# A change to a kernel

A Trainium2 kernel in raw Bass. Each change is traced through the code before it is run; then its result is given, and at the end why.

## The inputs

From the reference program:

~~~python
kernel_name = 'mk_perceiver_d2_seqx_r4_ae4c87'
~~~

The reference program's inputs, by name, type and shape:

~~~text
x: float32 [32, 64, 256]
ctx_1024: float32 [32, 256, 256]
mask_1x1xSxS2_ik1: int32 [1, 1, 64, 256]
L0_xattn_ln1_g: float32 [256]
L0_xattn_ln1_b: float32 [256]
L0_xattn_ln2_g: float32 [256]
L0_xattn_ln2_b: float32 [256]
L0_xattn_Wq: float32 [256, 1024]
L0_xattn_Wkv: float32 [256, 2048]
L0_xattn_Wo: float32 [1024, 256]
L0_attn_Wq: float32 [256, 256]
L0_attn_bq: float32 [256]
L0_attn_Wk: float32 [256, 256]
L0_attn_bk: float32 [256]
L0_attn_Wv: float32 [256, 256]
L0_attn_bv: float32 [256]
L0_attn_gamma: float32 [256]
L0_attn_beta: float32 [256]
L0_ffn_w_gate: int32 [768, 256]
L0_ffn_w_up: int32 [768, 256]
L0_ffn_w_down: int32 [256, 768]
L1_xattn_Wq: float32 [256, 256]
L1_xattn_bq: float32 [256]
L1_xattn_Wk: float32 [256, 256]
L1_xattn_bk: float32 [256]
L1_xattn_Wv: float32 [256, 256]
L1_xattn_bv: float32 [256]
L1_xattn_Wo: float32 [256, 256]
L1_xattn_bo: float32 [256]
L1_attn_ln_w: float32 [256]
L1_attn_ln_b: float32 [256]
L1_attn_Wi: float32 [64, 256]
L1_attn_bi: float32 [64]
L1_attn_Wf: float32 [64, 256]
L1_attn_bf: float32 [64]
L1_attn_Wz: float32 [64, 256]
L1_attn_bz: float32 [64]
L1_attn_Wo: float32 [64, 256]
L1_attn_bo: float32 [64]
L1_attn_Wp: float32 [256, 64]
L1_attn_bp: float32 [256]
L1_ffn_Wr: float32 [256, 8]
L1_ffn_br: float32 [8]
L1_ffn_W1: float32 [8, 256, 1024]
L1_ffn_b1: float32 [8, 1024]
L1_ffn_W2: float32 [8, 1024, 256]
L1_ffn_b2: float32 [8, 256]
~~~

## The kernel

This version passes the check below. Parts that the changes do not touch are left out, as marked.

~~~python
from contextlib import ExitStack
import concourse.bass as bass
from concourse import mybir
F32 = mybir.dt.float32
F32R = mybir.dt.float32r
I32 = mybir.dt.int32
ALU = mybir.AluOpType
ACT = mybir.ActivationFunctionType
AX = mybir.AxisListType
P = 128
D = 256
KD = D // P
B = 32
S = 64
S2 = 256
T = B * S
NT = T // P
# ... lines 18 to 27 left out
class Tools:
    def __init__(self, nc, ctx, stage):
        self.nc, self.ctx, self.stage = nc, ctx, stage
    def sb(self, name, shape, dt=F32):
        return self.ctx.enter_context(self.nc.sbuf_tensor(f"{self.stage}_{name}", shape, dt))
# ... lines 33 to 44 left out
    mm = None
# ... lines 46 to 50 left out
class TileStats:
# ... lines 52 to 68 left out
    def close(self, dve, c):
# ... lines 70 to 73 left out
        dve.tensor_tensor(tmp[:, 0, :], raw[:, :, 1], raw[:, :, 4], ALU.add).then_inc(self.stats, 1)
        dve.tensor_tensor(tmp[:, 1, :], raw[:, :, 1], raw[:, :, 4], ALU.subtract).then_inc(self.stats, 1)
        dve.tensor_tensor(tmp[:, 2, :], raw[:, :, 2], raw[:, :, 5], ALU.add).then_inc(self.stats, 1)
# ... lines 77 to 79 left out
        dve.tensor_scalar(tmp[:, 4, :], tmp[:, 2, :], self.gain / D, self.bias, ALU.mult, ALU.add).then_inc(self.stats, 1)
        dve.wait_ge(self.stats, base + 6)
        dve.scalar_tensor_tensor(out=self.vareps[:, at], in0=tmp[:, 3, :], scalar=0.25 * self.gain, in1=tmp[:, 4, :],
                                 op0=ALU.mult, op1=ALU.add).then_inc(self.stats, 1)
# ... lines 84 to 120 left out
class RightSide:
    def __init__(self, nc, ctx):
        self.nc, self.ctx = nc, ctx
    def sb(self, name, shape, dt=F32):
        return self.ctx.enter_context(self.nc.sbuf_tensor(f"right_{name}", shape, dt, side="right"))
def linear_feed(nc, k, x_sb, banks, w):
# ... lines 127 to 129 left out
    with ExitStack() as ctx:
# ... lines 131 to 191 left out
        def _(pool):
# ... lines 193 to 203 left out
            def add_beta(c):
                pool.wait_ge(l_xn, PER * (c + 1))
                at = slice(c * PER, (c + 1) * PER)
                pool.tensor_tensor(x_sb[:, at, :], x_sb[:, at, :], beta[:, :].unsqueeze(1).to_broadcast([P, PER, D]),
                                   ALU.add).then_inc(x_beta, 1)
# ... lines 209 to 234 left out
        def _(pe):
# ... lines 236 to 260 left out
            def states(t):
# ... lines 262 to 269 left out
                for b in range(2):
                    for m in range(KD):
                        mm = pe.matmul(st_bank[b][:, m * (P + 1):(m + 1) * (P + 1)],
                                       kk[b * S:(b + 1) * S, t % 2, m * P:(m + 1) * P],
                                       vext[b * S:(b + 1) * S, t % 2, m, :], start=True, stop=True)
                mm.then_inc(state_psum, 1)
            def contexts(t):
# ... lines 277 to 279 left out
                for b in range(2):
                    for m in range(KD):
                        at = t % PER * P + b * S
                        mm = pe.matmul(ctx_bank[b * S:(b + 1) * S, m * (P + 8):(m + 1) * (P + 8)],
                                       qt[:, t // PER % 2, m, at:at + S], kvm[:, t % 2, b, m, :], start=True, stop=True)
# ... lines 285 to 352 left out
        def _(act):
            def rows_apply(c):
                if c == Ahead.CHUNKS:
                    act.wait_ge(l_shift, 1)
                for i in range(PER):
                    t = PER * c + i
                    act.activation(xn[:, c % 2, i, :], x_sb[:, t, :], ACT.Identity, bias=shift_l[:, t:t + 1],
# ... lines 360 to 376 left out
            def ffn_apply(c):
                act.wait_ge(f_shift, c + 1)
                act.wait_ge(x_lin, PER * (c + 1))
                for i in range(PER):
                    t = PER * c + i
                    act.activation(fn[:, i, :], x_sb[:, t, :], ACT.Identity, bias=shift_f[:, t:t + 1],
# ... lines 383 to 430 left out
        def _(dve):
            def keys_values(t):
# ... lines 433 to 436 left out
                dve.tensor_tensor(kpre[:, t % 2, :], kv_bank[:, 0:D], bkv[:, 0:D], ALU.add).then_inc(k_pre, 1)
                dve.tensor_tensor(vext[:, t % 2, :, 0:P],
                                  kv_bank[:, D:2 * D].rearrange("p (m n) -> p m n", m=KD),
                                  bkv[:, D:2 * D].rearrange("p (m n) -> p m n", m=KD), ALU.add).then_inc(v_ready, 1)
# ... lines 441 to 451 left out
            def contexts(t):
# ... lines 453 to 465 left out
                dve.tensor_tensor(y[:, t % PER, :], ctxn[:, t % 2, :], xn[:, t // PER % 2, t % PER, :],
                                  ALU.add).then_inc(y_ready, 1)
# ... lines 468 to 470 left out
            def scale_rows(c):
                dve.wait_ge(norm_y.rstd_ready, c + 1)
                dve.wait_ge(x_beta, c + 1)
                for i in range(PER + 2):
# ... lines 475 to 478 left out
                    if 1 <= i <= PER:
                        dve.wait_ge(scaled, t)
                        dve.scalar_tensor_tensor(out=x_sb[:, t - 1, :], in0=y[:, i - 1, :], scalar=norm_y.rstd[:, t - 1:t],
                                                 in1=x_sb[:, t - 1, :], op0=ALU.mult, op1=ALU.add).then_inc(x_lin, 1)
                    if i >= 2:
                        dve.wait_ge(x_lin, t - 1)
                        norm_f.row(dve, x_sb[:, t - 2, :], t - 2)
                norm_f.close(dve, c)
            def rows_stats(c):
                for i in range(PER):
                    norm_l.row(dve, x_sb[:, PER * c + i, :], PER * c + i)
# ... lines 490 to 503 left out
            def residual(c, i):
                n = PER * c + i
                dve.wait_ge(down_psum, n + 1)
                dve.tensor_tensor(x_sb[:, n, :], x_sb[:, n, :], down_bank[n % 2][:, 0:D], ALU.add).then_inc(x_done, 1)
            def near_rows(c):
                dve.wait_ge(x_done, PER * (c + 1))
                for i in range(PER):
                    near.norm.row(dve, x_sb[:, PER * c + i, :], PER * c + i)
# ... lines 512 to 584 left out
def decoder(nc, k, x_sb, banks, w, out):
    HD, R = 16, 4
# ... lines 587 to 594 left out
    HALF_B = B // 2
    with ExitStack() as ctx:
# ... lines 597 to 608 left out
        with ExitStack() as inner:
            q_bd = Tools(nc, inner, "q").sb("bd", [P, B, KD, 2, S])
# ... lines 611 to 629 left out
        with ExitStack() as inner:
# ... lines 631 to 633 left out
            wo = att.sb("wo", [P, KD, D])
# ... lines 635 to 639 left out
            vz = att.sb("vz", [P, 2, 2, KD, R, 2 * W32])
            ones = att.sb("ones", [P, 2 * W32])
            mark = att.sb("mark", [P, 4])
            sc = att.sb("sc", [P, KD, R, S2])
            low = att.sb("low", [P, KD, R])
            p = att.sb("p", [P, KD, R, S2])
            pt = att.sb("pt", [P, KD, R, 2, P])
            rden = att.sb("rden", [P, KD * S])
            ot = att.sb("ot", [P, 2, KD, P])
# ... lines 649 to 664 left out
            return (lo if a else hi)[par][:, 1].rearrange("p (f n) -> p f n", f=NF)
        loads, consts, pre = sem("loads"), sem("consts"), sem("pre")
        a_xn, a_psum, a_xt = sem("a_xn"), sem("a_psum"), sem("a_xt")
        q_psum, q_act, q_dve = sem("q_psum"), sem("q_act"), sem("q_dve")
        ctx_in, c_hi, c_lo = [sem("ctx_in0"), sem("ctx_in1")], sem("c_hi"), sem("c_lo")
        k_psum, k_done, v_psum, v_done = sem("k_psum"), sem("k_done"), sem("v_psum"), sem("v_done")
        s_psum, s_low, p_ready, pt_psum, pt_done = sem("s_psum"), sem("s_low"), sem("p_ready"), sem("pt_psum"), sem("pt_done")
        o_psum, o_rec, o_read, w_psum, x_att = sem("o_psum"), sem("o_rec"), sem("o_read"), sem("w_psum"), sem("x_att")
        x_bo = sem("x_bo")
        late_loads, side_psum, b_cols, wr_split = sem("late_loads"), sem("side_psum"), sem("b_cols"), sem("wr_split")
        r_const = sem("r_const")
        r_xn, r_xt, r_gate, r_zo, r_out = sem("r_xn"), sem("r_xt"), sem("r_gate"), sem("r_zo"), sem("r_out")
        r_step, r_pre, r_exp, r_cell, r_tanh, r_h, x_bp = (sem(n) for n in
                                                           ("r_step", "r_pre", "r_exp", "r_cell", "r_tanh", "r_h", "x_bp"))
        m_xn, m_hi, m_lo = sem("m_xn"), sem("m_hi"), sem("m_lo")
        w_in, e_hi, e_lo = [sem("w_in0"), sem("w_in1")], sem("e_hi"), sem("e_lo")
        e_high, router_psum, gates_ready, b2_in = sem("e_high"), sem("router_psum"), sem("gates_ready"), sem("b2_in")
        h_psum, h_hi, h_f, h_lo = sem("h_psum"), sem("h_hi"), sem("h_f"), sem("h_lo")
        y_psum, y_read, x_step, x_done, stored = sem("y_psum"), sem("y_read"), sem("x_step"), sem("x_done"), sem("stored")
        proj_bank, s_bank, pt_bank, o_bank = banks[0], banks[2:6], banks[6:8], banks[1]
        h_bank, y_bank, router_bank = banks[2:4], banks[4:8], banks[0]
        s_q = -1.0 / HD ** 0.5
        in_slot = {}
        for c in range(NCH):
            for kind, first in (("rt", 11), ("rg", 13), ("ro", 17), ("mt", 23)):
                for j in range(2):
                    if 8 * c + first + j < B:
                        in_slot[8 * c + first + j] = (kind, c, j)
        in_step = {0: ("mt", 1, 1), 2: ("ro", 2, 0), 3: ("ro", 2, 1), 6: ("rt", 3, 0), 7: ("rt", 3, 1), 8: ("rg", 3, 0),
                   9: ("rg", 3, 1), 11: ("mt", 2, 0), 12: ("mt", 2, 1), 15: ("ro", 3, 0), 16: ("ro", 3, 1), 20: ("mt", 3, 0),
# ... lines 695 to 700 stand in the diff
            return {"rt": (r_xt, 2 * c + j + 1), "rg": ((r_gate, r_zo)[j], 2 * c + 2), "ro": (r_out, 2 * c + j + 1),
                    "mt": (m_lo, 2 * c + j + 1)}[kind]
        block = ctx.enter_context(nc.Block())
        @block.sync
        def _(sp):
            keys = rows(w["ctx_turned"])
            def context(i):
                if i >= 3:
                    sp.wait_ge(c_lo, i - 2)
                sp.dma_start(ctx_raw[:, i % 2], keys[:, :, i * 2 * S2:(i + 1) * 2 * S2]).then_inc(ctx_in[i % 2], 16)
            sp.dma_start(wo[:, :, :], rows(w["L1_xattn_Wo"])).then_inc(loads, 16)
            for half in range(2):
                sp.dma_start(mask_i[half * S:(half + 1) * S, :], w["mask_1x1xSxS2_ik1"]).then_inc(loads, 16)
            for t in range(2):
                sp.dma_start(bv[:, t, :], everywhere(w["L1_xattn_bv"])).then_inc(loads, 16)
            sp.dma_start(bo[:, :], everywhere(w["L1_xattn_bo"])).then_inc(loads, 16)
            with nc.allow_non_contiguous_dma(reason="vectors as columns"):
                sp.dma_start(lnw[:, :], column(w["L1_attn_ln_w"])).then_inc(late_loads, 16)
                sp.dma_start(lnb[:, :], column(w["L1_attn_ln_b"])).then_inc(late_loads, 16)
                sp.dma_start(wr[:, :, :], rows(w["L1_ffn_Wr"])).then_inc(late_loads, 16)
                for g, n in enumerate("ifzo"):
                    for half in range(2):
                        sp.dma_start(gate_bias[half * N:(half + 1) * N, g:g + 1],
                                     w[f"L1_attn_b{n}"].rearrange("(p a) -> p a", a=1)).then_inc(late_loads, 16)
            for g, n in enumerate("ifzo"):
                sp.dma_start(wg[:, :, g, :], rows(w[f"L1_attn_W{n}"])).then_inc(late_loads, 16)
            for half in range(2):
                sp.dma_start(wp[half * N:(half + 1) * N, :], w["L1_attn_Wp"]).then_inc(late_loads, 16)
            sp.dma_start(bp[:, :], everywhere(w["L1_attn_bp"])).then_inc(late_loads, 16)
            sp.dma_start(br[:, :], everywhere(w["L1_ffn_br"])).then_inc(late_loads, 16)
            sp.dma_start(b1r[:, :], w["L1_ffn_b1"].rearrange("e (f p) -> (e f) p", p=P)).then_inc(late_loads, 16)
            def load_weights(e):
                par = e % 2
                if e == 1:
                    sp.wait_ge(s_psum, B)
# ... lines 736 to 750 left out
            for c in range(NCH):
                sp.wait_ge(x_done, 4 * c + 4)
                sp.dma_start(out.rearrange("(t p) d -> p t d", p=P)[:, 4 * c:4 * c + 4, :],
                             x_sb[:, 4 * c:4 * c + 4, :]).then_inc(stored, 16)
# ... lines 755 to 762 left out
        def _(pool):
# ... lines 764 to 778 left out
            def output_bias(t):
                pool.wait_ge(r_xn, t + 1)
                pool.tensor_tensor(x_sb[:, t, :], x_sb[:, t, :], bp[:, :], ALU.add).then_inc(x_bp, 1)
# ... lines 782 to 787 left out
            for b in range(B):
# ... lines 789 to 801 left out
                    norm_r.power(pool, 3)
                if 3 <= g < 7:
                    output_bias(12 + g - 3)
                if g == 7:
                    norm_m.power(pool, 2)
                if g == 17:
                    norm_m.power(pool, 3)
        @block.tensor
        def _(pe):
            def turn_rows(c):
                for i in range(4):
                    t = 4 * c + i
                    pe.wait_ge(a_xn, t + 1)
                    if t >= 4:
                        pe.wait_ge(a_xt, t - 3)
                    for kd in range(KD):
                        mm = pe.transpose(banks[4 + i][:, kd * P:(kd + 1) * P], xn_a(t)[:, kd * P:(kd + 1) * P], k.ident[:, :])
                    mm.then_inc(a_psum, 1)
            def queries(c):
                pe.wait_ge(a_xt, 4 * c + 4)
                for m in range(KD):
                    if c >= 1:
                        pe.wait_ge((q_act, q_dve)[m], c)
                    for kd in range(KD):
                        mm = pe.matmul(s_bank[m][:, :], wq[:, kd, m * P:(m + 1) * P], xt_a(c)[:, kd, :],
                                       start=kd == 0, stop=kd == KD - 1)
                    mm.then_inc(q_psum, 1)
            def keys_proj(b):
                i, half = b // 2, b % 2
                if i >= 1:
# ... lines 832 to 839 stand in the diff
                mm.then_inc(k_psum, 1)
            def values_proj(b):
                i, half = b // 2, b % 2
                pe.wait_ge(k_done, b + 1)
                for t in range(2):
                    at = half * S2 + t * P
                    mm = product3(pe, proj_bank[:, t * D:(t + 1) * D], lambda a, kd: ctx_t[:, i % 2, a, kd, at:at + P],
                                  lambda a, kd: wv[:, a, kd, :])
                mm.then_inc(v_psum, 1)
            def energies(b):
                pe.wait_ge(k_done, b + 1)
                if b >= 1:
                    pe.wait_ge(s_low, 8 * b)
                for m in range(KD):
                    for r in range(R):
                        rows_r = slice(r * W32, (r + 1) * W32)
                        mm = pe.matmul(s_bank[r][:, m * S2:(m + 1) * S2], q_bd[rows_r, b, m].rearrange("p h q -> p (h q)"),
                                       kt[rows_r, b % 2, m, :], start=True, stop=True)
                mm.then_inc(s_psum, 1)
            def turn(b, m):
                for half in range(2):
                    pe.wait_ge(p_ready, 8 * b + 4 * m + 2 * half + 2)
                    if 2 * b + m >= 1:
                        pe.wait_ge(pt_done, 2 * (2 * b + m) - 1 + half)
                    if m == 1 and half == 1 and b in in_slot:
                        pe.wait_ge(*read_out(*in_slot[b]))
                    for n in range(2):
                        for t in range(2):
                            mm = pe.transpose(pt_bank[half][:, (2 * n + t) * P:(2 * n + t + 1) * P],
                                              p[:, m, 2 * half + n, t * P:(t + 1) * P], k.ident[:, :])
                    mm.then_inc(pt_psum, 1)
            def weigh(b, m):
                pe.wait_ge(pt_done, 2 * (2 * b + m) + 2)
                if m == 0:
# ... lines 874 to 879 stand in the diff
                            of = ones[:, par * W32:(par + 1) * W32] if what else vz[:, b % 2, t, m, r, par * W32:(par + 1) * W32]
                            mm = pe.matmul(o_bank[r * W32:(r + 1) * W32, (2 * what + m) * S:(2 * what + m + 1) * S], of,
                                           pt[:, m, r, t, par * S:(par + 1) * S], start=n == 0, stop=n == 3)
                if m == 1:
# ... lines 884 to 892 stand in the diff
                side = side_of(kind, c, j)
                if n >= 1:
                    pe.wait_ge(*read_out(*side_order[n - 1]))
                if kind in ("rt", "mt"):
                    pe.wait_ge(r_xn if kind == "rt" else m_xn, 4 * c + 2 * j + 2)
                    for i in range(2):
                        for kd in range(KD):
                            mm = pe.transpose(side[:, (2 * kd + i) * P:(2 * kd + i + 1) * P],
                                              (xn_r if kind == "rt" else xn_m)[:, 2 * j + i, kd * P:(kd + 1) * P], k.ident[:, :])
                if kind == "rg":
                    pe.wait_ge(r_xt, 2 * c + 2)
                    for g in range(2):
                        for half in range(2):
                            for kd in range(KD):
                                mm = pe.matmul(side[half * N:(half + 1) * N, g * SEG:(g + 1) * SEG], wg[:, kd, 2 * j + g, :],
                                               xt_r[:, kd, half * SEG:(half + 1) * SEG], start=kd == 0, stop=kd == KD - 1)
                if kind == "ro":
                    pe.wait_ge(r_h, c + 1)
                    for i in range(2):
                        mm = pe.matmul(side[:, i * D:(i + 1) * D], d1[j * N:(j + 1) * N, i * P:(i + 1) * P],
                                       wp[j * N:(j + 1) * N, :], start=True, stop=True)
                mm.then_inc(side_psum, 1)
            def hidden(e, n):
                c, at = n // NF, n % NF
                if n == 0:
                    pe.wait_ge(e_lo, 4 if e == 0 else 2 + 2 * e + 1)
                if e == 0 and at == 0:
                    pe.wait_ge(m_lo, 2 * c + 2)
                step = STEPS * e + n
                if step >= 2:
# ... lines 923 to 944 left out
            def router(c):
                pe.wait_ge(wr_split, 2)
                if c == 0:
                    pe.wait_ge(x_att, NT)
                for t in range(4 * c, 4 * c + 4):
                    mm = product3(pe, router_bank[:, t * E:(t + 1) * E], lambda a, kd: xt[:, c, a, kd, t % 4 * P:(t % 4 + 1) * P],
                                  lambda a, kd: wrs[:, a, kd, :])
                mm.then_inc(router_psum, 1)
            keys_proj(0)
            turn_rows(0)
            turn_rows(1)
            queries(0)
            values_proj(0)
            turn_rows(2)
            queries(1)
            turn_rows(3)
            queries(2)
            queries(3)
            pe.wait_ge(late_loads, 16 * 20)
            pe.wait_ge(a_xt, NT)
            pe.transpose(banks[7][:, 0:E * NF], b1r[:, :], k.ident[0:E * NF, 0:E * NF]).then_inc(side_psum, 1)
            pe.wait_ge(q_act, NCH)
            pe.wait_ge(q_dve, NCH)
            pe.wait_ge(b_cols, 1)
            pe.wait_ge(loads, 96)
            for b in range(B):
                energies(b)
                if b >= 1:
                    turn(b - 1, 1)
# ... lines 974 to 979 stand in the diff
                    values_proj(b + 1)
# ... lines 981 to 991 stand in the diff
                hidden(e, n % STEPS)
                if n == 1:
                    project_output(NT - 1)
                output((n - 1) // STEPS, (n - 1) % STEPS)
                if n - 1 in in_step:
                    if n == 1:
                        pe.wait_ge(o_read, B)
                    side_step(*in_step[n - 1])
                if n in (17, 18, 19, 26):
                    router((17, 18, 19, 26).index(n))
            output(E - 1, STEPS - 1)
        @block.scalar
        def _(act):
            def rows_turned(c):
                for i in range(4):
                    act.wait_ge(a_psum, 4 * c + i + 1)
                    act.copy(xt_a(c)[:, :, i * P:(i + 1) * P],
                             banks[4 + i][:, 0:D].rearrange("p (k n) -> p k n", k=KD)).then_inc(a_xt, 1)
            def queries(c):
                act.wait_ge(q_psum, KD * c + 1)
                for par in range(2):
                    ins = act.activation(q_bd[:, 8 * c:8 * c + 8, 0, par, :],
                                         s_bank[0][:, :].rearrange("p (b q) -> p b q", q=S), ACT.Identity,
                                         bias=q_bias[:, par, 0:1], scale=q_scale[:, par:par + 1])
                ins.then_inc(q_act, 1)
            def keys_proj(b):
                act.wait_ge(k_psum, b + 1)
                for m in range(KD):
                    ins = act.activation(kt[:, b % 2, m, :], proj_bank[:, m * S2:(m + 1) * S2], ACT.Identity,
# ... lines 1021 to 1088 left out
            for b in range(B):
# ... lines 1090 to 1094 left out
                for r in range(1, R):
                    weights_of(b, 0, r)
                if b + 1 < B:
                    keys_proj(b + 1)
                turn(b, 0)
                for r in range(R):
# ... lines 1101 to 1109 left out
            turn(B - 1, 1)
# ... lines 1111 to 1124 left out
        def _(dve):
# ... lines 1126 to 1132 left out
            def rows_stats(c):
                for t in range(4 * c, 4 * c + 4):
                    norm_a.row(dve, x_sb[:, t, :], t)
                norm_a.close(dve, c)
            def rows_apply(c):
                if c == Near.CHUNKS:
                    dve.wait_ge(norm_a.rstd_ready, 1)
                for t in range(4 * c, 4 * c + 4):
                    norm_a.apply(dve, xn_a(t), x_sb[:, t, :], t).then_inc(a_xn, 1)
            def queries(c):
                dve.wait_ge(q_psum, KD * c + 2)
                for par in range(2):
                    ins = dve.tensor_scalar(q_bd[:, 8 * c:8 * c + 8, 1, par, :],
                                            s_bank[1][:, :].rearrange("p (b q) -> p b q", q=S), q_scale[:, par:par + 1],
                                            q_bias[:, par, 1:2], ALU.mult, ALU.add)
                ins.then_inc(q_dve, 1)
            def values_proj(b):
                dve.wait_ge(v_psum, b + 1)
                if b >= 2:
                    dve.wait_ge(o_psum, b - 1)
                to = vz[:, b % 2].rearrange("p t m r e -> p (t m r e)").rearrange("p (u e) -> p u e", e=2 * W32)
                src = proj_bank[:, :].rearrange("p (u h e) -> p u h e", h=2, e=HD)
                bias = bv[:, :, :].rearrange("p t (u h e) -> p (t u) h e", h=2, e=HD)
                for par in range(2):
                    at = par * (W32 + HD)
                    ins = dve.tensor_tensor(to[:, :, at:at + HD], src[:, :, par, :], bias[:, :, par, :], ALU.add)
                ins.then_inc(v_done, 1)
            def lowest(b, m, first, last):
                dve.wait_ge(s_psum, b + 1)
                if b >= 1:
                    dve.wait_ge(p_ready, 8 * (b - 1) + 4 * m + last)
                at = 2 * m + first // 2
                dve.memset(mark[:, at:at + 1], 0.0)
                for r in range(first, last):
                    dve.tensor_tensor_reduce(sc[:, m, r, :], s_bank[r][:, m * S2:(m + 1) * S2], mask[:, :], 1.0, 3e38, ALU.add,
                                             ALU.min, low[:, m, r:r + 1]).then_inc(s_low, 1)
            def normalise(b):
                dve.wait_ge(o_psum, b + 1)
                i, half = b // 2, b % 2
                if i >= 2:
                    dve.wait_ge(w_psum, i - 1)
                dve.reciprocal(rden[:, :], o_bank[:, KD * S:2 * KD * S]).then_inc(o_rec, 1)
                dve.wait_ge(o_rec, b + 1)
                dve.tensor_tensor(ot[:, i % 2, :, half * S:(half + 1) * S], o_bank[:, 0:KD * S].rearrange("p (m q) -> p m q", q=S),
                                  rden[:, :].rearrange("p (m q) -> p m q", q=S), ALU.mult).then_inc(o_read, 1)
            def add_bias(i):
                dve.tensor_tensor(x_sb[:, i, :], x_sb[:, i, :], bo[:, :], ALU.add).then_inc(x_bo, 1)
# ... lines 1180 to 1186 stand in the diff
            def cell_apply(c):
                dve.wait_ge(norm_r.rstd_ready, c + 1)
                if c >= 1:
                    dve.wait_ge(r_xt, 2 * c)
                for i in range(4):
                    norm_r.apply(dve, xn_r[:, i, :], x_sb[:, 4 * c + i, :], 4 * c + i).then_inc(r_xn, 1)
            def cell_rows_high(c):
                dve.wait_ge(r_gate, 2 * c + 2)
                s.give(dve.tensor_scalar(li, li, -20.0, None, ALU.max))
                s.give(dve.tensor_scalar(lf, lf, -20.0, None, ALU.max))
                dve.wait_ge(s.sem, s.n)
                s.give(dve.tensor_copy(d1, li))
                dve.wait_ge(s.sem, s.n)
            def cell_run(c):
                seg = lambda v: v.rearrange("p (g s) -> p g s", s=S)
                s.give(dve.tensor_tensor(seg(d1)[:, :, 0:1], seg(li)[:, :, 0:1], seg(lf)[:, :, 0:1], ALU.max))
                dve.wait_ge(s.sem, s.n)
                s.give(dve.memset(seg(lf)[:, :, 0:1], FORGET))
                dve.wait_ge(s.sem, s.n)
                s.give(dve.tensor_tensor_scan(m_run, lf, d1, 0.0, ALU.add, ALU.max))
                dve.wait_ge(s.sem, s.n)
            def cell_weights(c):
                seg = lambda v: v.rearrange("p (g s) -> p g s", s=S)
                dve.tensor_tensor(d1, li, m_run, ALU.subtract).then_inc(r_pre, 1)
                fs = f[:, :].rearrange("p (g s) -> p g s", s=S)
                s.give(dve.tensor_tensor(fs[:, :, 1:S], seg(lf)[:, :, 1:S], seg(m_run)[:, :, 0:S - 1], ALU.add))
                s.give(dve.memset(fs[:, :, 0:1], FORGET))
                dve.wait_ge(s.sem, s.n)
                dve.tensor_tensor(f[:, :], f[:, :], m_run, ALU.subtract).then_inc(r_pre, 1)
            def cell_scan(c):
# ... lines 1217 to 1220 left out
                dve.tensor_tensor_scan(lf, f[:, :], d1, 0.0, ALU.mult, ALU.add).then_inc(r_cell, 1)
            def cell_output(c):
                dve.wait_ge(r_tanh, c + 1)
                dve.wait_ge(r_zo, 2 * c + 2)
                dve.scalar_tensor_tensor(out=d1, in0=o[:, :], scalar=1.0, in1=li, op0=ALU.add, op1=ALU.mult).then_inc(r_h, 1)
            def side_read(kind, c, j):
                side = side_of(kind, c, j)
                if kind == "rg" and j == 0:
                    dve.wait_ge(side_psum, side_place[kind, c, j] + 2)
                    for g, to in enumerate((li, lf)):
                        dve.tensor_scalar(to, side[:, g * SEG:(g + 1) * SEG], gate_bias[:, g:g + 1], 20.0, ALU.add,
                                          ALU.min).then_inc(r_gate, 1)
                if kind == "ro":
# ... lines 1234 to 1236 left out
                    dve.tensor_tensor(x_sb[:, t:t + 2, :], x_sb[:, t:t + 2, :], side[:, :].rearrange("p (t d) -> p t d", t=2),
                                      ALU.add).then_inc(r_out, 1)
                    dve.wait_ge(r_out, 2 * c + j + 1)
                    for i in range(2):
                        norm_m.row(dve, x_sb[:, t + i, :], t + i)
# ... lines 1242 to 1246 left out
            def moe_apply(c):
# ... lines 1248 to 1250 left out
                for i in range(4):
                    norm_m.apply(dve, xn_m[:, i, :], x_sb[:, 4 * c + i, :], 4 * c + i).then_inc(m_xn, 1)
# ... lines 1253 to 1308 left out
            for par in range(2):
                s.give(dve.tensor_reduce(own[:, par:par + 1], k.head_mask[:, :].rearrange("p (r a) -> p r a", a=2)[:, :, par],
                                         AX.X, ALU.add))
            dve.wait_ge(s.sem, s.n)
            s.give(dve.tensor_scalar(q_scale[:, :], own[:, :], s_q, None, ALU.mult))
            dve.wait_ge(s.sem, s.n)
            for par in range(2):
                s.give(dve.tensor_scalar(q_bias[:, par, :], bq[:, :], q_scale[:, par:par + 1], None, ALU.mult))
            dve.wait_ge(s.sem, s.n)
            dve.engine_nop().then_inc(pre, 1)
            rows_apply(1)
            rows_apply(2)
            rows_stats(3)
            queries(0)
            rows_apply(3)
            dve.wait_ge(loads, 96)
            dve.wait_ge(consts, 4)
            values_proj(0)
            queries(1)
            s.give(dve.tensor_scalar(mask[:, :], mask_i, 0.0, MASKED, ALU.is_equal, ALU.mult))
            queries(2)
            queries(3)
            def late_constants():
                dve.wait_ge(late_loads, 16 * 20)
                dve.tensor_scalar(wp[:, :], wp[:, :], 0.5, None, ALU.mult).then_inc(r_const, 1)
                dve.tensor_scalar(o_bias[:, :], gate_bias[:, 3:4], 0.5, None, ALU.mult).then_inc(r_const, 1)
                dve.wait_ge(wr_split, 1)
                dve.tensor_tensor(wrs[:, 1], wr[:, :, :], wrs[:, 0].bitcast(F32), ALU.subtract).then_inc(wr_split, 1)
            for b in range(B):
                slot_head(b)
# ... lines 1339 to 1352 stand in the diff
                slot_late(b)
                if b == 2:
                    late_constants()
            each = lambda v: v[:, :].unsqueeze(2).to_broadcast([P, NT, E])
            def go(ins):
                s.give(ins)
                dve.wait_ge(s.sem, s.n)
            def entmax():
                dve.wait_ge(router_psum, NCH)
                go(dve.tensor_tensor(xs[:, :, :], router_bank[:, 0:NT * E].rearrange("p (t e) -> p t e", e=E),
                                     br[:, :].unsqueeze(1).to_broadcast([P, NT, E]), ALU.add))
                go(dve.tensor_scalar(xs[:, :, :], xs[:, :, :], 0.5, None, ALU.mult))
                go(dve.tensor_reduce(top[:, :], xs[:, :, :], AX.X, ALU.max))
                s.give(dve.tensor_scalar(tau[:, :], top[:, :], 1.0, None, ALU.subtract))
                go(dve.tensor_scalar(dm[:, :], top[:, :], (1.0 / E) ** 0.5, None, ALU.subtract))
                go(dve.tensor_tensor(dm[:, :], dm[:, :], tau[:, :], ALU.subtract))
                go(dve.tensor_tensor(dif[:, :, :], xs[:, :, :], each(tau), ALU.subtract))
                go(dve.scalar_tensor_tensor(out=sq[:, :, :], in0=dif[:, :, :], scalar=0.0, in1=dif[:, :, :],
                                            op0=ALU.max, op1=ALU.mult))
                go(dve.tensor_reduce(f_lo[:, :], sq[:, :, :], AX.X, ALU.add))
                go(dve.tensor_scalar(f_lo[:, :], f_lo[:, :], 1.0, None, ALU.subtract))
                for it in range(BISECTIONS):
                    step = 0.5 ** (it + 1)
                    if 8 <= it < 24:
                        split_piece(2, it - 8)
                    go(dve.scalar_tensor_tensor(out=tau_m[:, :], in0=dm[:, :], scalar=step, in1=tau[:, :],
                                                op0=ALU.mult, op1=ALU.add))
                    go(dve.tensor_tensor(dif[:, :, :], xs[:, :, :], each(tau_m), ALU.subtract))
                    go(dve.scalar_tensor_tensor(out=sq[:, :, :], in0=dif[:, :, :], scalar=0.0, in1=dif[:, :, :],
                                                op0=ALU.max, op1=ALU.mult))
                    go(dve.tensor_reduce(f_m[:, :], sq[:, :, :], AX.X, ALU.add))
# ... lines 1384 to 1387 left out
                    go(dve.scalar_tensor_tensor(out=tau[:, :], in0=inc[:, :], scalar=step, in1=tau[:, :],
                                                op0=ALU.mult, op1=ALU.add))
                go(dve.tensor_reduce(f_m[:, :], sq[:, :, :], AX.X, ALU.add))
# ... lines 1391 to 1394 left out
            def weigh(e, c, src, last=False, pieces=()):
                for i in range(4):
                    t = 4 * c + i
                    if i < len(pieces):
                        split_piece(e + 1, pieces[i])
                    dve.scalar_tensor_tensor(out=x_sb[:, t, :], in0=src(t), scalar=xs[:, t, e:e + 1], in1=x_sb[:, t, :],
                                             op0=ALU.mult, op1=ALU.add).then_inc(x_done if last else x_step, 1)
                if not last:
                    weigh.steps += 4
                    dve.wait_ge(x_step, weigh.steps)
            weigh.steps = 0
            bias_of = lambda e: lambda t: b2[:, e, :]
            def weigh_first(c):
                for e in range(2):
                    weigh(e, c, lambda t: (kept if e else acc)[:, t, :])
                    weigh(e, c, bias_of(e))
            def add_output(e, c, split_next):
                chunk = NCH * e + c
                own_pieces = range(6 * c, min(6 * c + 6, 16)) if split_next else ()
                weigh(e, c, bias_of(e), pieces=own_pieces[0:3])
                dve.wait_ge(y_psum, chunk + 1)
                last = e == E - 1
                weigh(e, c, lambda t: y_bank[c % 2 * 2 + t % 4 // 2][:, t % 2 * D:(t % 2 + 1) * D], last,
# ... lines 1418 to 1420 left out
            normalise(B - 1)
# ... lines 1422 to 1457 left out
class RowStats:
# ... lines 1459 to 1471 left out
    def finish(self, dve, base):
        raw, tmp, n = self.raw, self.tmp, self.n
        dve.wait_ge(self.stats, base + n)
        dve.tensor_tensor(tmp[:, 0, :], raw[:, :, 1], raw[:, :, 4], ALU.add).then_inc(self.stats, 1)
        dve.tensor_tensor(tmp[:, 1, :], raw[:, :, 1], raw[:, :, 4], ALU.subtract).then_inc(self.stats, 1)
        dve.tensor_tensor(tmp[:, 2, :], raw[:, :, 2], raw[:, :, 5], ALU.add).then_inc(self.stats, 1)
# ... lines 1478 to 1480 left out
        dve.tensor_scalar(tmp[:, 4, :], tmp[:, 2, :], self.gain / D, self.bias, ALU.mult, ALU.add).then_inc(self.stats, 1)
        dve.wait_ge(self.stats, base + n + 6)
        dve.scalar_tensor_tensor(out=self.vareps[:, :], in0=tmp[:, 3, :], scalar=0.25 * self.gain, in1=tmp[:, 4, :],
                                 op0=ALU.mult, op1=ALU.add).then_inc(self.stats, 1)
# ... lines 1485 to 1491 left out
def latent_attention(nc, k, x_sb, banks, w):
    INNER = 1024
    HD = 64
    NU = INNER // P
    LK = S2 + S
    ALL = 2 * LK
    COUPLES = NT // 2
    with ExitStack() as ctx:
# ... lines 1500 to 1508 left out
        wo = tools.sb("wo", [P, 2, NU, D], F32R)
# ... lines 1510 to 1529 left out
        w_in = [sem(n + "_in") for n in ("wq", "wk", "wv", "wo")]
        w_hi = [sem(n + "_hi") for n in ("wq", "wk", "wv", "wo")]
        w_lo = [sem(n + "_lo") for n in ("wq", "wk", "wv", "wo")]
# ... lines 1533 to 1538 left out
        v_psum, v_done, l_psum, l_done = sem("v_psum"), sem("v_done"), sem("l_psum"), sem("l_done")
# ... lines 1540 to 1542 left out
        proj_bank, s_bank, pt_bank, o_bank, g_bank = banks[0:2], banks[2:4], (banks[4], banks[7]), banks[5], banks[6]
        weights = ((wq, "L0_xattn_Wq", 0), (None, "L0_xattn_Wkv", 0), (wv, "L0_xattn_Wkv", INNER), (wo, "L0_xattn_Wo", None))
# ... lines 1545 to 1570 left out
        def bank_of(kind, c, off, a):
            return proj_bank[place[kind, 2 * c + off, a] % 2]
        def read_out(kind, i, a):
            if kind == "g":
                return g_lo, 2 * (NU * i + a) + 2
            if kind == "v":
                return v_done, 8 * i + (a + 1)
# ... lines 1578 to 1599 left out
        def _(sp):
# ... lines 1601 to 1627 left out
            sp.dma_start(x_sb[:, 0:2, :], rows_x[:, 0:2, :]).then_inc(x_in[0], 16)
# ... lines 1629 to 1635 left out
            sp.dma_start(x_sb[:, 2:NT, :], rows_x[:, 2:NT, :]).then_inc(x_in[1], 16)
# ... lines 1637 to 1707 left out
        def _(pe):
# ... lines 1709 to 1738 left out
            def keys_weight(n):
                if n == 0:
                    pe.wait_ge(w_in[1], 16)
                for hp in (2 * n, 2 * n + 1):
                    for kd in range(KD):
                        at_w = kd * INNER + hp * P
                        mm = pe.transpose((s_bank + [o_bank, g_bank])[n][:, (hp % 2 * KD + kd) * P:(hp % 2 * KD + kd + 1) * P],
# ... lines 1746 to 1759 left out
            def values(c, off, a):
# ... lines 1761 to 1764 left out
                for n in range(2):
                    at_col = b * (LK + S) + n * P
# ... lines 1767 to 1777 left out
            def project_output(c, off, _a):
# ... lines 1779 to 1783 left out
                for hp in range(NU):
                    for j, (x, y) in enumerate(PASSES):
                        mm = pe.matmul(dst[:, 0:D], at[:, x, hp, :], wo[:, y, hp, :], start=hp == 0 and j == 0,
# ... lines 1787 to 1805 left out
            def weigh(c, off, hp):
                i = 2 * c + off
                if hp % 2 == 0:
                    pe.wait_ge(v_done, 8 * i + hp + 2)
                if hp % 4 == 0:
                    pe.wait_ge(l_done, 2 * i + hp // 4 + 1)
                wait(pe, o_lo, NU * i + hp)
                pe.wait_ge(pt_done, 16 * i + 2 * hp + 2)
                for b in range(2):
                    for t in range(3):
                        for h in range(2):
                            col = hp % 2 * P + h * HD
                            at_v, at_p = hp * P + h * HD, (2 if t == 2 else 3 * b + t) * P + h * S
                            of = v_l[:, b, at_v:at_v + HD] if t == 2 else v[:, hp // 2 % 2, 2 * b + t, col:col + HD]
                            mm = pe.matmul(o_bank[h * HD:(h + 1) * HD, b * S:(b + 1) * S], of, pt[:, at_p:at_p + S],
                                           start=t == 0, stop=t == 2)
                mm.then_inc(o_psum, 1)
            do = {"m": latents_turned, "t": context_turned, "q": queries, "g": query_keys, "v": values,
                  "l": latent_values, "w": project_output}
            def slot(c, off, s, first, last):
# ... lines 1826 to 1837 left out
                if begun:
                    weigh(c, *after(off, s, 1))
# ... lines 1840 to 1855 left out
            weigh(COUPLES - 1, 1, NU - 1)
            project_output(COUPLES - 1, 1, 0)
        @block.scalar
        def _(act):
# ... lines 1860 to 1878 left out
            def values(c, off, a):
                act.wait_ge(v_psum, 8 * (2 * c + off) + a + 1)
                vp, b = a // 2, a % 2
                act.copy(v[:, vp % 2, 2 * b:2 * b + 2, :].rearrange("p t n -> p (t n)"),
                         bank_of("v", c, off, a)[:, :]).then_inc(v_done, 1)
            def latent_values(c, off, a):
                act.wait_ge(l_psum, 2 * (2 * c + off) + a + 1)
                for b in range(2):
                    own = slice(b * S, (b + 1) * S)
                    ins = act.copy(v_l[own, b, a * 512:(a + 1) * 512], bank_of("l", c, off, a)[own, :])
                ins.then_inc(l_done, 1)
            def keys_weight(n):
                act.wait_ge(wk_psum, n + 1)
                act.copy(wk_t[:, 2 * n:2 * n + 2, :].rearrange("p u n -> p (u n)"), (s_bank + [o_bank, g_bank])[n][:, :]).then_inc(wk_done, 1)
            def query_keys(c, off, hp):
# ... lines 1894 to 1896 left out
                for h, bank in enumerate((g_bank, bank_of("g", c, off, hp))):
                    act.copy(qk[:, hp % 2, 0, :, :, h * S:(h + 1) * S],
# ... lines 1899 to 1908 left out
            def output(c, off, hp):
                act.wait_ge(o_psum, NU * (2 * c + off) + hp + 1)
                act.copy(at[:, 0, hp, :], o_bank[:, 0:P]).then_inc(o_hi, 1)
# ... lines 1912 to 1956 left out
        def _(dve):
# ... lines 1958 to 1993 left out
            def query_keys(c, off, hp):
                n = NU * (2 * c + off) + hp
                for h, bank in enumerate((g_bank, bank_of("g", c, off, hp))):
                    dve.wait_ge(g_hi, 2 * n + h + 1)
                    cols = lambda x: qk[:, hp % 2, x, :, :, h * S:(h + 1) * S]
# ... lines 1999 to 2004 left out
            def normalise(c, off, hp, h):
                u = 2 * hp + h
                now = 16 * (2 * c + off) + u + 1
                dve.wait_ge(p_exp, now)
                dve.reciprocal(rinv[:, u:u + 1], rsum[:, u:u + 1]).then_inc(p_inv, 1)
                dve.wait_ge(p_inv, now)
                cols = p[:, hp % 2, h * LK:(h + 1) * LK]
                dve.tensor_scalar(cols, cols, rinv[:, u:u + 1], None, ALU.mult).then_inc(p_ready, 1)
            def output(c, off, hp):
                dve.wait_ge(o_hi, NU * (2 * c + off) + hp + 1)
                dve.tensor_tensor(at[:, 1, hp, :], o_bank[:, 0:P], at[:, 0, hp, :].bitcast(F32),
                                  ALU.subtract).then_inc(o_lo, 1)
            def residual(c, off):
                i = 2 * c + off
                dve.wait_ge(w_psum, i + 1)
                dve.tensor_tensor(x_sb[:, i, :], x_sb[:, i, :], bank_of("w", c, off, 0)[:, 0:D], ALU.add).then_inc(x_done, 1)
            def latents_apply(t):
                norm_x.apply(dve, xl[:, t, :], x_sb[:, t, :], t - 2).then_inc(xl_ready, 1)
            def slot(c, off, s, first, last):
# ... lines 2024 to 2030 left out
                normalise(c, off, s, 0)
                normalise(c, off, s, 1)
                if first and off == 0:
# ... lines 2034 to 2036 left out
                    for t in range(2 * s + 2, min(2 * s + 4, NT)):
                        norm_x.row(dve, x_sb[:, t, :], t - 2)
# ... lines 2039 to 2047 left out
                if s == 4 and 1 <= i <= 4 * Ahead.CHUNKS:
                    dve.wait_ge(x_done, i)
                    k.ahead.norm.row(dve, x_sb[:, i - 1, :], i - 1)
# ... lines 2051 to 2070 left out
            for t in range(2):
                norm_a.row(dve, x_sb[:, t, :], t)
# ... lines 2073 to 2076 left out
            for t in range(2):
                norm_a.apply(dve, xl[:, t, :], x_sb[:, t, :], t).then_inc(xl_ready, 1)
# ... lines 2079 to 2093 left out
class Shared:
    def __init__(self, nc, ctx):
        self.nc, self.ctx, self.of_stage = nc, ctx, []
    def sem(self, name):
        return self.ctx.enter_context(self.nc.semaphore(name))
# ... lines 2099 to 2105 left out
def perceiver(nc, w, scratch, out):
    ctx = ExitStack()
    with ctx:
        k = Shared(nc, ctx)
        x_sb = ctx.enter_context(nc.sbuf_tensor("x_sb", [P, NT, D], F32))
        k.ident = ctx.enter_context(nc.sbuf_tensor("ident", [P, P], F32))
        k.head_mask = ctx.enter_context(nc.sbuf_tensor("head_mask", [P, 8], F32))
        banks = [ctx.enter_context(nc.psum_tensor(f"bank{i}", [P, 512], F32)) for i in range(8)]
        k.scratch = scratch
        with ExitStack() as inner:
            k.ahead = Ahead(nc, inner)
            latent_attention(nc, k, x_sb, banks, w)
# ... lines 2118 to 2120 left out
            linear_feed(nc, k, x_sb, banks, w)
            k.end_stage()
        decoder(nc, k, x_sb, banks, w, out)
# ... lines 2124 to 2126 left out
def kernel(**inputs):
# ... lines 2128 to 2134 left out
    laid["ctx_1024"] = laid["ctx_1024"].reshape(B * S2, D)
    laid["ctx_turned"] = laid["ctx_1024"].T
    laid["mask_1x1xSxS2_ik1"] = laid["mask_1x1xSxS2_ik1"].reshape(S, S2)
# ... lines 2138 to 2148 left out
    return r.results[0]["out_x"].reshape(B, S, D)
~~~

## The check

Each version is built for the chip and then run in the instruction-level simulator with its race detector on. The run must end, and the outputs must be finite and agree with the reference within bounds. A version can fail by a data race, a semaphore race, a deadlock, NaN or inf, wrong values, a read of memory that it has not written, or a refusal by the build. The simulator fills memory that was never written with NaN and refuses most reads of bytes that still belong to an earlier tile.

## Change 1, to the kernel above

~~~diff
--- before.py
+++ after.py
@@ -695,6 +695,8 @@
                    21: ("mt", 3, 1)}
         side_order = [in_slot[b] for b in sorted(in_slot)] + [in_step[n] for n in sorted(in_step)]
         side_place = {u: n for n, u in enumerate(side_order)}
+        def projected(i):
+            return proj_bank[:, 0:D] if i == NT - 1 else o_bank[:, 2 * KD * S:2 * KD * S + D]
         def side_of(kind, c, j):
             return banks[7] if side_place[kind, c, j] < len(in_slot) else banks[1]
         def read_out(kind, c, j):
@@ -832,8 +834,6 @@
                     pe.wait_ge(c_lo, i)
                 if b >= 1:
                     pe.wait_ge(v_done, b)
-                if b >= 4 and b % 2 == 0:
-                    pe.wait_ge(x_att, b // 2 - 1)
                 for m in range(KD):
                     mm = product3(pe, proj_bank[:, m * S2:(m + 1) * S2], lambda a, kd: wk[:, a, kd, m * P:(m + 1) * P],
                                   lambda a, kd: ctx_t[:, i % 2, a, kd, half * S2:(half + 1) * S2])
@@ -874,6 +874,8 @@
                     pe.wait_ge(v_done, b + 1)
                     if b >= 1:
                         pe.wait_ge(o_read, b)
+                if m == 0 and b >= 2:
+                    pe.wait_ge(x_att, b // 2)
                 for what in range(2):
                     for n, (par, t) in enumerate(((0, 0), (0, 1), (1, 0), (1, 1))):
                         for r in range(R):
@@ -884,9 +886,10 @@
                     mm.then_inc(o_psum, 1)
             def project_output(i):
                 pe.wait_ge(o_read, 2 * i + 2)
-                pe.wait_ge(v_done, min(2 * i + 4, B))
+                if i == NT - 1:
+                    pe.wait_ge(v_done, B)
                 for m in range(KD):
-                    mm = pe.matmul(proj_bank[:, 0:D], ot[:, i % 2, m, :], wo[:, m, :], start=m == 0, stop=m == KD - 1)
+                    mm = pe.matmul(projected(i), ot[:, i % 2, m, :], wo[:, m, :], start=m == 0, stop=m == KD - 1)
                 mm.then_inc(w_psum, 1)
             def side_step(kind, c, j):
                 n = side_place[kind, c, j]
@@ -974,6 +977,7 @@
                 if b + 1 < B:
                     keys_proj(b + 1)
                 if b >= 1:
+                    weigh(b - 1, 0)
                     weigh(b - 1, 1)
                 turn(b, 0)
                 if b + 1 < B:
@@ -981,11 +985,11 @@
                 if b in in_slot:
                     pe.wait_ge(pt_done, 4 * b + 2)
                     side_step(*in_slot[b])
-                weigh(b, 0)
                 if b >= 2 and b % 2 == 0:
                     project_output(b // 2 - 1)
             turn(B - 1, 1)
             hidden(0, 0)
+            weigh(B - 1, 0)
             weigh(B - 1, 1)
             for n in range(1, E * STEPS):
                 e = n // STEPS
@@ -1180,7 +1184,7 @@
             def residual(i):
                 dve.wait_ge(w_psum, i + 1)
                 dve.wait_ge(x_bo, i + 1)
-                dve.tensor_tensor(x_sb[:, i, :], x_sb[:, i, :], proj_bank[:, 0:D], ALU.add).then_inc(x_att, 1)
+                dve.tensor_tensor(x_sb[:, i, :], x_sb[:, i, :], projected(i), ALU.add).then_inc(x_att, 1)
             def cell_rows(t):
                 dve.wait_ge(x_att, t + 1)
                 norm_r.row(dve, x_sb[:, t, :], t)
@@ -1339,14 +1343,13 @@
                 if b >= 3 and b % 2 == 1:
                     residual(b // 2 - 1)
                 lowest(b, 0, 0, R)
-                lowest(b, 1, 0, 2)
-                if b >= 1:
-                    normalise(b - 1)
-                lowest(b, 1, 2, R)
+                lowest(b, 1, 0, R)
                 if b % 2 == 0 and b // 2 + 1 < NT:
                     split_keys(b // 2 + 1)
                 if b % 2 == 1:
                     add_bias(b // 2)
+                if b >= 1:
+                    normalise(b - 1)
                 slot_early(b)
                 if b + 1 < B:
                     values_proj(b + 1)
~~~

### Trace

1. The diff, hunk by hunk.
 - `projected(i)`: new view, `proj_bank[:, 0:D]` for i = 15, otherwise `o_bank` columns 256:512.
 - PE `keys_proj`: drops the `x_att` wait at even b >= 4.
 - PE `weigh`: for m == 0 and b >= 2 adds `wait_ge(x_att, b // 2)`.
 - PE `project_output`: waits `v_done` only for i = 15 and writes `projected(i)`.
 - PE loop: `weigh(b - 1, 0)` moves next to `weigh(b - 1, 1)`, and `weigh(b, 0)` goes from slot b. The tail gains `weigh(B - 1, 0)`.
 - DVE `residual`: reads `projected(i)`.
 - DVE loop: one `lowest(b, 1, 0, R)` replaces two, and `normalise(b - 1)` goes after `split_keys` and `add_bias`.

2. Shape of the new destination. `KD * S` is 128, so `2 * KD * S` is 256 and the slice is 256:512, 256 fp32 columns of a 512-column bank. `weigh` writes `(2 * what + m) * S`, that is columns 0 to 255. The ranges are disjoint and fit 2 KiB. PE may write PSUM and DVE reads one PSUM operand with SBUF `x_sb`, which is legal.

3. Do the start flags hurt? The Trainium skill's PSUM page says a first matmul clears the bits, not the data, of the whole bank on the quadrants written, so an open group there would lose its sum. `project_output` issues m = 0 and m = 1 back to back over all four quadrants. In `weigh`, each r is its own quadrant and n runs 0 to 3 with no other group of that quadrant between. No PE call now stands between `weigh(b - 1, 0)` and `weigh(b - 1, 1)`. The finished m = 0 columns keep their data when m = 1 starts. Numbers are kept.

4. Can PE write bank 1 while DVE reads it in `residual`? Project(0) is issued at the end of PE slot 2. The next bank 1 writer is `weigh(2, 0)` in slot 3, which waits `x_att >= 1`. `residual(0)` runs at DVE slot 3 and increments `x_att` to 1. Middle: project(7) in slot 16, then `weigh(16, 0)` in slot 17 waits 8, which `residual(7)` gives at DVE slot 17. Last: project(14) in slot 30, `weigh(30, 0)` in slot 31 waits 15, given by `residual(14)` at DVE slot 31. `weigh(3, 0)` waits 1 again, already met. Collision closed by the `x_att` wait.

5. Can PE write bank 1 while `normalise` reads it? `project_output(i)` waits `o_read >= 2 * i + 2`, so both batches of the pair have been read. `weigh(b, 0)` waits `o_read >= b`, the read of batch b-1. `normalise(b)` itself waits `o_psum >= b + 1`, incremented by the last matmul of `weigh(b, 1)`. `dve.reciprocal` and the multiply both precede the `o_read` increment. Ordered both ways.

6. Is bank 0 still safe with the `keys_proj` wait gone? That wait covered the residual reads of `proj_bank`. For i < 15 nothing of the projection is there now. `keys_proj(b)` keeps `v_done >= b`, the read of the previous values. For i = 15 the projection waits `v_done >= 32`, as `min(34, 32)` gave before. `router(0)` later waits `x_att >= NT`, which covers the read of the last residual. The count agrees.

7. Does `ot` reuse rest on a removed wait? `normalise(4)` writes `ot[:, 0]` and waits `w_psum >= 1`, project(0) in slot 2. `normalise(6)` waits 2, project(1) in slot 4. Each is issued well before. Fine.

8. `pt[:, 0]` now lives longer: filled after `turn(b, 0)` in slot b, read by `weigh(b, 0)` in slot b+1. The next fill follows `pt_psum` of `turn(b + 1, 0)`, issued after both weighs of slot b+1. The skill states that matmuls start and complete in program order, so that increment follows the weigh reads. The evacuation code is left out, but its source data does not exist before that point. `weigh(b, 0)` waits `pt_done >= 4 * b + 2`, the fill of its own half pair. Correct data is read.

9. `vz` reuse: DVE `values_proj(b)` waits `o_psum >= b - 1`. Filling batch 2 waits 1, raised by `weigh(0, 1)`, which follows `weigh(0, 0)` on PE. PE issues it in slot 1, before `values_proj(2)` of the same slot. Batch 31 waits 30, from `weigh(29, 1)` in slot 30. Closed.

10. Cycle search, slot 3. DVE starts with `residual(0)`, needing `w_psum` from PE slot 2, which needs `o_read >= 2` from `normalise(1)` in DVE slot 2. `normalise(1)` needs `o_psum >= 2` from `weigh(1, 1)`, PE slot 2, before project(0). That weigh needs `o_read >= 1` (DVE slot 1) and `pt_done >= 8`, which follows `turn(1, 1)` earlier in PE slot 2. No edge returns. At slot 31 the same chain gives `x_att` 15 before DVE needs `o_psum` 31.

11. Does the merged `lowest` block DVE before something ACT needs? It waits `p_ready >= 8 * (b - 1) + 4 + 4 = 8 * b`, all weights of b-1. The old first half waited 8b-2 and the second 8b, before the same slot's later work. These weights need `s_low` up to 8b, given in DVE slot b-1, and PE turns of slot b-1 at most; the PE in slot b-1 needs only `normalise(b - 3)` for its weigh. For odd b-1 no projection intervenes; for even b-1 it waits `normalise(b - 2)`, already in DVE slot b-1. `s_low` rises by eight per batch in the same order, and `mark` only loses the memset of column 3; no printed line reads it.

12. `normalise(b - 1)` after `split_keys`: the body of that helper is left out. PE `keys_proj(b + 1)` at odd b takes `c_lo >= (b + 1) // 2`, supplied by the split of the preceding even slot, so the weigh behind it is not held by the current slot. `add_bias` touches `x_sb` and `bo` only.

13. Tail. `hidden(0, 0)` stood before `weigh(31, 1)` already and writes `banks[2]` side, not bank 1. `weigh(31, 0)` waits `x_att >= 15`, `o_read >= 31`, `v_done >= 32`, all from the DVE loop. `o_psum` reaches 32, `normalise(31)` follows, then project(15) into bank 0. The side steps in bank 1 still wait `o_read >= B`, and `x_att` 15 has passed on PE by then. The weight load behind `s_psum >= B` never implied that the last weighs were done, so moving one m half weakens nothing visible there.

14. The riskiest new access is the DVE residual read of bank 1 beside the next `weigh`. The line `pe.wait_ge(x_att, b // 2)` closes it on each trip, and `o_read` closes the other side. The forecast is a pass, with left-out slot helpers as the remaining doubt.

Verdict before the run: it passes the check (chance of passing: 88 in 100).

### Result

The version passed the check. It also gave the right result on a Trainium2 chip.

## Why change 1 passed

A near version failed with a data race:

~~~text
PsumBankConflict: PSUM bank conflict (core 0): PE WRITE(bank1) and the earlier DVE READ(bank1) both use PSUM bank 1, partitions 0-31, and nothing orders them: the earlier instruction is DVE instruction #2165 and engine PE is only synchronized with DVE instructions through #2161.
Prior Instruction I-29707 : DVE TensorTensor wait:S[dec_x_bo]>=1 out=[dt.float32@x_sb_set:[[4096, 128], [1, 256]]] in=[dt.float32@x_sb_set:[[4096, 128], [1, 256]], dt.float32@bank1_set+256:[[512, 128], [1, 256]]] op=AluOpType.add  update:S[dec_x_att]++1
[cut]
~~~

From that version to this one:

~~~diff
--- before.py
+++ after.py
@@ -876,5 +876,5 @@
                         pe.wait_ge(o_read, b)
                 if m == 0 and b >= 2:
-                    pe.wait_ge(x_att, (b + 1) // 2 - 1)
+                    pe.wait_ge(x_att, b // 2)
                 for what in range(2):
                     for n, (par, t) in enumerate(((0, 0), (0, 1), (1, 0), (1, 1))):
~~~

Moving projections 0 to 14 to columns 256:512 of `o_bank` (bank 1) puts a DVE read in the bank the next `weigh` writes. The riskiest pair is `residual(i)` against `weigh(2 * i + 2, 0)`. `project_output(0)` ends PE slot 2 and `weigh(2, 0)` opens the weighs of slot 3. Disjoint columns do not help: the Trainium skill's PSUM page puts collisions at bank × quadrant. The code line that orders them is `pe.wait_ge(x_att, b // 2)`. It asks 1 at b = 2, 8 at b = 16 and 15 at b = 30, exactly the count after residuals 0, 7 and 14.

The near version asked `(b + 1) // 2 - 1`. This equals `b // 2` for odd b but is one lower for even b: 0 at b = 2. Its message shows a DVE add reading `bank1_set+256` with `S[dec_x_bo]>=1`, which is `residual(0)`. PE was synchronised only through DVE #2161, before the read at #2165. The PE write is not named in the text; likely `weigh(2, 0)`.

PE's writes of bank 1 after the `normalise` reads hold through `o_read`: `project_output(i)` waits `2 * i + 2`, `weigh(b, 0)` waits b. Bank 0 no longer holds projections 0 to 14, so the wait dropped from `keys_proj` guarded nothing left there. The chip run was right too.

The trace in hindsight. The forecast was right. Step 4 decided it, and its counts (1, 8, 15) recount correctly. Step 11 is false in "needs only `normalise(b - 3)` for its weigh": in PE slot b-1, `weigh(b - 2, 0)` also waits `v_done >= b - 1`, `pt_done`, and from b = 4 `x_att >= (b - 2) // 2`. At b = 6 that is 2, given by `residual(1)` in DVE slot 5, so no cycle follows. Step 13 placed `hidden(0, 0)` in `banks[2]` from left-out lines and did not test that its `e_lo` and `m_lo` waits now precede `weigh(B - 1, 0)`. Step 12's "not held by the current slot" is true of `c_lo` only: at odd b from 3, `weigh(b - 1, 0)` also waits the `x_att` count that `residual(b // 2 - 1)` gives at the head of the same DVE slot, as step 4 says. Steps 8 and 12 also leaned on left-out bodies. The pass settles these doubts for hangs and races in the simulated build.

To carry over. When a result moves into free columns of a PSUM bank another engine's reads share, compute the wait value for even and odd trips against the count the last read leaves. Disjoint columns do not order a PE write against a DVE read of the same bank and quadrant.
